# A change to a kernel

A Trainium2 kernel in Tile for eight cores. Each change is traced through the code before it is run; then its result is given, and at the end why.

## The inputs

From the reference program:

~~~python
kernel_name = 'mk_conv_preact_d2_conv_nhwc768_r2_94e408'
~~~

The reference program's inputs, by name, type and shape, before any split over the cores:

~~~text
x: bfloat16 [4, 32, 32, 384]
L0_conv_in_proj_w: bfloat16 [384, 384]
L0_conv_conv_w: bfloat16 [192, 1, 3, 3]
L0_conv_conv_b: bfloat16 [192]
L0_conv_x_proj_w: bfloat16 [4, 56, 192]
L0_conv_dt_projs_w: bfloat16 [4, 192, 24]
L0_conv_dt_projs_b: bfloat16 [4, 192]
L0_conv_A_logs: bfloat16 [768, 16]
L0_conv_Ds: bfloat16 [768]
L0_conv_out_norm_g: bfloat16 [192]
L0_conv_out_norm_b: bfloat16 [192]
L0_conv_out_proj_w: bfloat16 [384, 192]
L1_conv_w_qkv: bfloat16 [384, 1152]
L1_conv_b_qkv: bfloat16 [1152]
L1_conv_w_proj: bfloat16 [384, 384]
L1_conv_b_proj: bfloat16 [384]
L1_conv_rel_pos_h: bfloat16 [95, 32]
L1_conv_rel_pos_w: bfloat16 [95, 32]
~~~

## The kernel

This version passes the check below. Parts that the changes do not touch are left out, as marked.

~~~python
import ml_dtypes
import numpy as np
import concourse.bass as bass
import concourse.tile as tile
from concourse import mybir
from concourse.libnrt import PhysicalAddress, logical_to_physical_core_id
from concourse.replica_groups import get_dma_mask_from_physical
F32 = mybir.dt.float32
BF = mybir.dt.bfloat16
AF = mybir.ActivationFunctionType
ALU = mybir.AluOpType
AX = mybir.AxisListType
PSUM = bass.MemoryType.PSUM
GROUPS = [list(range(8))]
def input_shard_spec():
    return {
        "x": (("core_a", "core_b"), None, None, None),
        "L0_conv_dt_projs_w": (None, "hbm", None),
        "L0_conv_dt_projs_b": (None, "hbm"),
    }
def _np_consts():
    bf = ml_dtypes.bfloat16
# ... lines 23 to 59 left out
def kernel(tc, ins, outs):
    nc = tc.nc
    out = outs[0]
    V, S, G, T, Y = nc.vector, nc.scalar, nc.gpsimd, nc.tensor, nc.sync
# ... lines 64 to 68 left out
    with ExitStack() as es:
        P = es.enter_context(tc.tile_pool(name="pers", bufs=1))
        W = es.enter_context(tc.tile_pool(name="work", bufs=2))
        esC = ExitStack()
        C = esC.enter_context(tc.tile_pool(name="scanp", bufs=1))
        esA = ExitStack()
        A = esA.enter_context(tc.tile_pool(name="pa", bufs=1))
        PS = es.enter_context(tc.tile_pool(name="ps", bufs=1, space=PSUM))
        bigs = {}
        def big_pool(name, bufs):
            if "es" in bigs:
                bigs["es"].close()
            bigs["es"] = ExitStack()
            bigs["pool"] = bigs["es"].enter_context(tc.tile_pool(name=name, bufs=1, space=PSUM, reuse_waits="tile"))
            bigs["bufs"] = bufs
        big_pool("ps_a", 2)
        es.callback(lambda: bigs["es"].close())
        def big(name):
            return bigs["pool"].tile([128, 1024], F32, name=name, tag="big", bufs=bigs["bufs"])
        def small(name):
            return PS.tile([128, 512], F32, name=name, tag="small", bufs=3)
        def opst(name):
            return PS.tile([128, 512], F32, name=name, tag="ops", bufs=1)
        def mm(o, l, r, start=True, stop=True):
            return T.matmul(o, l, r, start=start, stop=stop)
        xtok = A.tile([128, 8, 384], BF, name="xtok")
# ... lines 95 to 97 left out
        ident = P.tile([128, 128], BF, name="ident")
        S.dma_start(out=ident[:], in_=consts["ident"][:])
        grp = P.tile([128, 3, 32], F32, name="grp")
        S.dma_start(out=grp[:], in_=consts["grp"][:])
        grpt = P.tile([32, 384], F32, name="grpt")
        S.dma_start(out=grpt[:], in_=consts["grpt"][:])
        w1 = A.tile([96, 2, 2, 384], BF, name="w1")
        wi = ins["L0_conv_in_proj_w"].rearrange("(g h p) c -> h p g c", g=2, h=2)
        cw = A.tile([96, 2, 9], BF, name="cw")
        cwv = ins["L0_conv_conv_w"].rearrange("d a y x -> d (a y x)")
        vecs = P.tile([96, 3, 2], BF, name="vecs")
        xpw = A.tile([112, 2, 2, 96], BF, name="xpw")
        xpv = ins["L0_conv_x_proj_w"].rearrange("k c d -> (k c) d").rearrange("(q m) d -> m q d", q=2)
        xpd = A.tile([24, 2, 4, 96], BF, name="xpd")
        wo = C.tile([128, 3, 2, 96], BF, name="wo")
        wov = ins["L0_conv_out_proj_w"].rearrange("(i p) d -> p i d", p=128)
        hs = ((0, half), (1, other))
        def vec_load(q, nm):
            for s, hv in hs:
                Y.dma_start(out=vecs[:, q, s:s + 1], in_=ins[nm].rearrange("(d o) -> d o", o=1)[bass.ds(hv * 96, 96), :])
        for s, hv in hs:
            Y.dma_start(out=w1[:, s, :, :], in_=wi[bass.ds(hv, 1), :, :, :])
        for s, hv in hs:
            Y.dma_start(out=cw[:, s, :], in_=cwv[bass.ds(hv * 96, 96), :])
        dtw = A.tile([96, 4, 24], BF, name="dtw")
        Y.dma_start(out=dtw[:], in_=ins["L0_conv_dt_projs_w"].rearrange("k d r -> d k r"))
        for s, hv in hs:
            Y.dma_start(out=xpd[:, s, :, :], in_=ins["L0_conv_x_proj_w"].rearrange("k c d -> c k d")[0:24, :, bass.ds(hv * 96, 96)])
        for s, hv in hs:
            Y.dma_start(out=xpw[:, :, s, :], in_=xpv[:, :, bass.ds(hv * 96, 96)])
        vec_load(0, "L0_conv_conv_b")
        dtb = A.tile([96, 4], BF, name="dtb")
        Y.dma_start(out=dtb[:], in_=ins["L0_conv_dt_projs_b"].rearrange("k d -> d k"))
        alog = A.tile([12, 4, 128], BF, name="alog")
        av = ins["L0_conv_A_logs"].rearrange("r n -> (r n)").rearrange("(k h j p) -> h j k p", k=4, h=2, j=12)
        Y.dma_start(out=alog[:], in_=av[bass.ds(half, 1), :, :, :])
        dsk = A.tile([96, 4], BF, name="dsk")
        dsv = ins["L0_conv_Ds"].rearrange("(k d) -> d k", k=4)
        Y.dma_start(out=dsk[:], in_=dsv[bass.ds(half * 96, 96), :])
        for s, hv in hs:
            Y.dma_start(out=wo[:, :, s, :], in_=wov[:, :, bass.ds(hv * 96, 96)])
        sel = P.tile([128, 184], BF, name="sel")
        S.dma_start(out=sel[:], in_=consts["sel"][:])
        mhalf = P.tile([128, 8], F32, name="mhalf")
        G.memset(mhalf[:], -0.5)
        pad = A.tile([96, 2, 34, 34], BF, name="pad")
        G.memset(pad[:], 0.0)
        def group_stats(bs, fill=None, work=()):
            mv = W.tile([128, 3, 2], F32, name="mv")
            for i in range(3):
                V.bn_aggr(mv[:, i, :], bs[:, i, :, :])
            m2 = W.tile([128, 3, 1], F32, name="m2")
            V.tensor_tensor(m2[:], mv[:, :, 0:1], mv[:, :, 0:1], ALU.mult)
            V.tensor_tensor(mv[:, :, 1:2], mv[:, :, 1:2], m2[:], ALU.add)
            gp = opst("gp")
            for i in range(3):
                mm(gp[0:32, 0:2], grp[:, i, :], mv[:, i, :], start=(i == 0), stop=(i == 2))
            for f in work:
                f()
            if fill is not None:
                warm(3, fill)
            gs = W.tile([32, 4], F32, name="gs")
            V.tensor_copy(gs[:, 0:2], gp[0:32, 0:2])
            V.tensor_tensor(gs[:, 2:3], gs[:, 0:1], gs[:, 0:1], ALU.mult)
            V.scalar_tensor_tensor(gs[:, 3:4], gs[:, 1:2], 1e-5, gs[:, 2:3], ALU.add, ALU.subtract)
            G.tensor_tensor(gs[:, 1:2], gs[:, 3:4], mhalf[0:32, 0:1], ALU.pow)
            V.scalar_tensor_tensor(gs[:, 2:3], gs[:, 0:1], -1.0, gs[:, 1:2], ALU.mult, ALU.mult)
            gb = opst("gb")
            for i in range(3):
                mm(gb[:, 2 * i:2 * i + 2], grpt[:, i * 128:(i + 1) * 128], gs[:, 1:3])
            if fill is not None:
                warm(2, fill)
            rs = W.tile([128, 3, 2], F32, name="rs")
            V.tensor_copy(rs[:], gb[:, 0:6].rearrange("p (a b) -> p a b", a=3))
            return rs
        xT = P.tile([128, 3, 1024], BF, name="xT")
        bs0 = W.tile([128, 3, 2, 6], F32, name="bs")
        for n in range(2):
            for c in range(3):
                pt = small("xps")
                for i in range(4):
                    mm(pt[:, i * 128:(i + 1) * 128], xtok[:, 4 * n + i, c * 128:(c + 1) * 128], ident[:])
                V.bn_stats(bs0[:, c, n, :], pt[:])
                S.copy(xT[:, c, n * 512:(n + 1) * 512], pt[:])
        H2 = (slice(0, 512), slice(512, 1024))
        xn = A.tile([128, 3, 1024], BF, name="xn")
        def warm(n, src):
            for _ in range(n):
                pt = small("warm")
                mm(pt[:], ident[:], src)
        w1T = A.tile([128, 3, 2, 2, 96], BF, name="w1T")
        dg = A.tile([96, 2, 9, 96], BF, name="dg")
        dtT = A.tile([24, 4, 96], BF, name="dtT")
        MT = A.tile([96, 2, 4, 96], BF, name="MT")
        xpB = C.tile([96, 2, 4, 8, 16], BF, name="xpB")
        xpC = C.tile([96, 2, 4, 8, 16], BF, name="xpC")
        Acol = C.tile([128, 48], F32, name="Acol")
        dsum = A.tile([96, 1], F32, name="dsum")
        dsd = C.tile([96, 96], BF, name="dsd")
        cwf = A.tile([96, 9], F32, name="cwf")
        perm = P.tile([128, 128], BF, name="perm")
        woT = P.tile([96, 2, 384], BF, name="woT")
        def tr_w1(c):
            pt = small("w1t")
            for g in range(4):
                mm(pt[:, g * 96:(g + 1) * 96], w1[:, g // 2, g % 2, c * 128:(c + 1) * 128], ident[0:96, 0:96])
            S.copy(w1T[:, c, :, :, :], pt[:, 0:384].rearrange("p (a b c) -> p a b c", a=2, b=2))
        def diag(s):
            G.tensor_tensor(dg[:, s, :, :], ident[0:96, 0:96].unsqueeze(1).broadcast_to([96, 9, 96]),
                            cw[:, s, :].unsqueeze(2).broadcast_to([96, 9, 96]), ALU.mult)
        def tr_dt():
            pt = small("dtt")
            for k in range(4):
                mm(pt[0:24, k * 96:(k + 1) * 96], dtw[:, k, :], ident[0:96, 0:96])
            S.copy(dtT[:], pt[0:24, 0:384].rearrange("p (k d) -> p k d", k=4))
        def tr_mt(s):
            pt = small("mt")
            for k in range(4):
                mm(pt[0:96, k * 96:(k + 1) * 96], xpd[:, s, k, :], dtT[:, k, :])
            S.copy(MT[:, s, :, :], pt[0:96, 0:384].rearrange("p (k d) -> p k d", k=4))
        def tr_bc(s):
            pt = small("xpt")
            for q in range(2):
                mm(pt[0:96, q * 112:(q + 1) * 112], xpw[:, q, s, :], ident[0:112, 0:112])
            pv = pt[0:96, 0:224].rearrange("p (k c) -> p k c", k=4)
            S.copy(xpB[:, s, :, :, :], pv[:, :, 24:40].unsqueeze(2).broadcast_to([96, 4, 8, 16]))
            S.copy(xpC[:, s, :, :, :], pv[:, :, 40:56].unsqueeze(2).broadcast_to([96, 4, 8, 16]))
        def tr_a():
            pt = small("alt")
            for k in range(4):
                mm(pt[:, 12 * k:12 * k + 12], alog[:, k, :], ident[0:12, 0:12])
            V.tensor_scalar(Acol[:], pt[:, 0:48], 80.0, None, ALU.min)
        xc = C.tile([96, 2, 1024], BF, name="xc")
        xcc = C.tile([96, 2, 1024], BF, name="xcc")
        gsz = P.tile([96, 2, 1024], BF, name="gsz")
        bsz = P.tile([96, 2, 1024], BF, name="bsz")
        delta = C.tile([96, 4, 1024], BF, name="delta")
        du = C.tile([96, 4, 1024], BF, name="du")
        Br, Cr = {}, {}
        def in_proj(s, g, n):
            pt = small(f"ip{g}")
            for c in range(3):
                mm(pt[0:96, :], w1T[:, c, s, g, :], xn[:, c, H2[n]], start=(c == 0), stop=(c == 2))
            return pt
        def bc_rep(k, which, p, eng):
            src = xc if k % 2 == 0 else xcc
            wt, store = ((xpB, Br), (xpC, Cr))[which]
            if p == 0 and k % 2 == 0:
                store[k // 2] = C.tile([128, 2, 2, 512], BF, name="BC"[which] + "r", bufs=2)
            pt = (small if k < 2 else opst)(f"bc{k}")
            for s in range(2):
                mm(pt[:], wt[:, s, k, :, :].rearrange("p a b -> p (a b)"), src[:, s, p::2], start=(s == 0), stop=(s == 1))
            if eng is S:
                S.copy(store[k // 2][:, k % 2, p, :], pt[:])
            else:
                V.tensor_copy(store[k // 2][:, k % 2, p, :], pt[:])
        E = mybir.EngineType
        with tc.manual_schedule(engines={E.Activation, E.DVE, E.PE, E.Pool}):
# ... lines 256 to 275 left out
            acc = A.tile([96, 16, 32], F32, name="acc")
# ... lines 277 to 283 left out
            def xcc_copy(s):
                V.tensor_copy(xcc[:, s, :].rearrange("p (w h) -> p w h", w=32), xc[:, s, :].rearrange("p (h w) -> p w h", w=32))
# ... lines 286 to 299 left out
            def dt_proj(k):
                src = xc if k % 2 == 0 else xcc
                pt = big(f"dt{k}")
                for p in range(2):
                    for s in range(2):
                        mm(pt[0:96, H2[p]], MT[:, s, k, :], src[:, s, p::2], start=(s == 0), stop=(s == 1))
                S.activation(delta[:, k, :], pt[0:96, :], AF.Softplus, bias=dtb[:, k:k + 1])
            def du_mul(k):
                src = xc if k % 2 == 0 else xcc
                (V if k < 1 else G).tensor_tensor(du[:, k, :].rearrange("p (t m) -> p t m", t=2), delta[:, k, :].rearrange("p (t m) -> p t m", t=2),
                                                   src[:, 0, :].rearrange("p (m t) -> p t m", t=2), ALU.mult)
# ... lines 311 to 332 left out
        wq = P.tile([128, 3, 1152], BF, name="wq")
        bq = P.tile([128, 2, 6], BF, name="bq")
        wp = P.tile([128, 3, 384], BF, name="wp")
        ropeq = P.tile([128, 2, 512], BF, name="ropeq")
        ropek = P.tile([128, 2, 1024], BF, name="ropek")
        kext = P.tile([128, 12, 1024], BF, name="kext")
        relp = P.tile([64, 2, 4, 32], BF, name="relp")
        bvc = P.tile([128, 3], BF, name="bvc")
        bpr = P.tile([1, 384], BF, name="bpr")
        qext = P.tile([128, 12, 512], BF, name="qext")
        wqs = P.tile([128, 3, 2, 128], BF, name="wqs")
        cen = P.tile([96, 2, 96], BF, name="cen")
        def const_loads():
            D = Y.dma_start
# ... lines 347 to 380 left out
        one1 = P.tile([1, 128], BF, name="one1")
        G.memset(one1[:], 1.0)
        onec = P.tile([96, 1], BF, name="onec")
        G.memset(onec[:], 1.0)
        bpv = P.tile([1, 384], BF, name="bpv")
        rt = P.tile([128, 128], BF, name="rt")
# ... lines 387 to 405 left out
        def wqs_work():
            for i in range(3):
                wv = wq[:, i, 0:768].rearrange("p (b c m t) -> p b c m t", b=2, c=3, t=2)
                ws = wqs[:, i, :, :].rearrange("p b (m t) -> p b m t", t=2)
                for t in range(2):
                    S.copy(ws[:, :, :, t], wv[:, :, 0, :, 1 - t])
                yield
        def gate_work():
            for s in range(2):
                S.activation(gsz[:, s, :], gsz[:, s, :], AF.Silu)
            for s in range(2):
                S.activation(bsz[:, s, :], gsz[:, s, :], AF.Identity, scale=gcol[:, 2 + s:3 + s])
                S.activation(gsz[:, s, :], gsz[:, s, :], AF.Identity, scale=gcol[:, s:s + 1])
        gcol = C.tile([96, 4], F32, name="gcol")
        spread = C.tile([96, 1536], BF, name="spread")
        Y.dma_start(out=spread[:], in_=consts["spread"][:])
        hb = [C.tile([128, 2, 514], BF, name=f"hb{i}") for i in range(3)]
# ... lines 423 to 425 left out
        one16 = C.tile([16, 96], BF, name="one16")
        G.memset(one16[:], 1.0)
        yy = P.tile([96, 2, 512], BF, name="yy")
        scr = P.tile([1, 1], F32, name="scr")
        big_pool("ps_b", 1)
        yps = [bigs["pool"].tile([128, 512], F32, name=f"yps{p}") for p in range(2)]
        for p in range(2):
            mm(yps[p][0:96, :], dsd[:], xc[:, 0, p::2], start=True, stop=False)
        def y_acc(k, p, lhs, rhs, stop=False):
            if k % 2 == 0:
                mm(yps[p][0:96, :], lhs, rhs, start=False, stop=stop)
                return
            rv = rhs.rearrange("p (a b h) -> p b h a", a=16, b=2)
            yv = [t_[0:96, :].rearrange("p (h q a) -> p q h a", h=16, q=2) for t_ in yps]
            for b in range(2):
                mm(yv[b][:, p, :, :], lhs, rv[:, b, :, :], start=False, stop=stop)
        esA.close()
        esW = ExitStack()
        WA = esW.enter_context(tc.tile_pool(name="wa", bufs=2, reuse_waits="tile"))
        side, wside, loads = side_work(), wqs_work(), const_loads()
        E = mybir.EngineType
        NB = 24
        st = {}
        def where(b):
            dr, j = b // 12, b % 12
            F, L = (0, 1) if dr == 0 else (1, 0)
            return dr, j, F, L
        def load(b, part=None):
            dr, j, F, L = where(b)
            if part == 1:
                r = slice(8 * j, 8 * j + 8)
                Y.dma_start(out=st[b]["dur"][:], in_=du[r, 2 * dr:2 * dr + 2, :].unsqueeze(1).broadcast_to([8, 16, 2, 1024]))
                return
            dtr = WA.tile([128, 2, 1024], BF, name="dtr", bufs=2)
            dur = WA.tile([128, 2, 1024], BF, name="dur", bufs=2)
            r = slice(8 * j, 8 * j + 8)
            for t_, src in ((dtr, delta), (dur, du))[:1 if part == 0 else 2]:
                Y.dma_start(out=t_[:], in_=src[r, 2 * dr:2 * dr + 2, :].unsqueeze(1).broadcast_to([8, 16, 2, 1024]))
            st[b] = dict(dtr=dtr, dur=dur)
        def decay(b):
            dr, j, F, L = where(b)
            d = st[b]
            ds = big("dsum")
            for t in range(2):
                for p in range(2):
                    mm(ds[:, H2[t]], spread[:, 128 * j:128 * j + 128], delta[:, 2 * dr + t, H2[p]], start=(p == 0), stop=(p == 1))
            a = WA.tile([128, 2, 2, 512], BF, name="a", bufs=3)
            ap = WA.tile([128, 2, 512], F32, name="ap", bufs=3)
            for t in range(2):
                c = 12 * (2 * dr + t) + j
                S.activation(a[:, t, :, :].rearrange("p a b -> p (a b)"), d["dtr"][:, t, :], AF.Exp, scale=Acol[:, c:c + 1])
            for t in range(2):
                c = 12 * (2 * dr + t) + j
                S.activation(ap[:, t, :], ds[:, H2[t]], AF.Exp, scale=Acol[:, c:c + 1])
            d.update(a=a, ap=ap)
        def inject(b):
            dr, j, F, L = where(b)
            d = st[b]
            db = WA.tile([128, 2, 2, 512], BF, name="db", bufs=3)
            dv = d["dur"][:].rearrange("p t (a m) -> p t a m", a=2)
            for t in range(2):
                (V if b == 0 or (b == 1 and t == 0) else G).tensor_tensor(db[:, t, :, :], dv[:, t, :, :], Br[dr][:, t, :, :], ALU.mult)
            d.update(db=db)
        def fold(b):
            dr, j, F, L = where(b)
            d = st[b]
            t1 = WA.tile([128, 2, 512], BF, name="t1", bufs=2)
            V.tensor_tensor(t1[:], d["a"][:, :, L, :], d["db"][:, :, F, :], ALU.mult)
            bps = []
            for t in range(2):
                bp = small("bp")
                mm(bp[:], ident[:], t1[:, t, :], start=True, stop=False)
                mm(bp[:], ident[:], d["db"][:, t, L, :], start=False, stop=True)
                bps.append(bp)
            d["bp"] = bps
        def cross(b):
            dr, j, F, L = where(b)
            d = st[b]
            cfa = WA.tile([128, 2, 512], BF, name="cfa", bufs=2)
            V.tensor_tensor(cfa[:], d["a"][:, :, F, :], Cr[dr][:, :, F, :], ALU.mult)
            d["cfa"] = cfa
        def scan(b):
            dr, j, F, L = where(b)
            d = st[b]
            h = hb[b % 3]
            for t in range(2):
                o, x0, x1_ = h[:, t, 1:513], d["ap"][:, t, :], d["bp"][t][:]
                if dr == 0:
                    V.tensor_tensor_scan(o, x0, x1_, 0.0, ALU.mult, ALU.add)
                else:
                    V.tensor_tensor_scan(o[:, ::-1], x0[:, ::-1], x1_[:, ::-1], 0.0, ALU.mult, ALU.add)
        def emit_y(b):
            dr, j, F, L = where(b)
            d = st.pop(b)
            h = hb[b % 3]
            pv_ = slice(0, 512) if dr == 0 else slice(2, 514)
            g1 = WA.tile([128, 2, 512], BF, name="g1", bufs=2)
            g2 = WA.tile([128, 2, 512], BF, name="g2", bufs=2)
            V.tensor_tensor(g1[:], h[:, :, 1:513], Cr[dr][:, :, L, :], ALU.mult)
            V.tensor_tensor(g2[:], d["cfa"][:], h[:, :, pv_], ALU.mult)
            w = sel[:, 88 - 8 * j:184 - 8 * j]
            end = b == NB - 1
            for t, q, gg in ((1, L, g1), (1, F, g2), (0, L, g1), (0, F, g2)) if end else ((1, L, g1), (0, L, g1), (1, F, g2), (0, F, g2)):
                y_acc(2 * dr + t, q, w, gg[:, t, :], stop=end and t == 0)
                if end and t == 0:
                    (S.copy if q == L else V.tensor_copy)(yy[:, q, :], yps[q][0:96, :])
            if end:
                S.activation(scr[:], mhalf[0:1, 0:1], AF.Exp)
        dct = {}
        def direct_a(k):
            F = k // 2
            cb = WA.tile([16, 512], BF, name="cb", bufs=1)
            V.tensor_tensor(cb[:], Br[k // 2][0:16, k % 2, F, :], Cr[k // 2][0:16, k % 2, F, :], ALU.mult)
            dct[k] = opst("cb_ps")
            mm(dct[k][0:96, :], one16[:], cb[:])
        def direct_b(k):
            F = k // 2
            tm = WA.tile([96, 512], BF, name="tm", bufs=1)
            V.tensor_tensor(tm[:], dct[k][0:96, :], du[:, k, H2[F]], ALU.mult)
            y_acc(k, F, ident[0:96, 0:96], tm[:])
        with tc.manual_schedule(engines={E.Activation, E.DVE, E.PE, E.SP, E.Pool}):
# ... lines 547 to 558 left out
            inject(1)
            for b in range(NB):
                if b >= 1:
                    for _ in range(2):
                        next(loads, None)
                if b + 3 < NB:
                    load(b + 3)
                if b + 2 < NB:
                    inject(b + 2)
                if b == 1:
                    for s in range(2):
                        G.tensor_scalar(gcol[:, s:s + 1], vecs[:, 1, s:s + 1], 1.0 / 192, None, ALU.mult)
                        G.tensor_copy(gcol[:, 2 + s:3 + s], vecs[:, 2, s:s + 1])
                scan(b)
                if b + 1 < NB:
                    fold(b + 1)
                    cross(b + 1)
                if b + 2 < NB:
                    decay(b + 2)
                emit_y(b)
                if b < 8:
                    bc_rep(2 + b // 2 % 2, b // 4, b % 2, S)
                elif b < 12 or 14 <= b < 18:
                    i = b - 8 if b < 12 else b - 10
                    (direct_b if i % 2 else direct_a)(i // 2)
                else:
                    next(side, None)
                if b in (14, 15, 16):
                    next(wside)
                if b == NB - 2:
                    gate_work()
            for _ in side:
# ... lines 591 to 596 left out
        B = es.enter_context(tc.tile_pool(name="pb", bufs=1, reuse_waits="tile"))
        WB = es.enter_context(tc.tile_pool(name="wb", bufs=2, reuse_waits="tile"))
        vext = B.tile([128, 8, 12, 33], BF, name="vext")
        G.memset(vext[:, :, :, 32:33], 1.0)
        yo = B.tile([96, 2, 512], BF, name="yo")
# ... lines 602 to 606 left out
                mask = get_dma_mask_from_physical(arm.pa.phys, d)
                cc.remote_dma(yo[:], yy[:], remote_sem=cc.sems[0], pid=pa.pnc, routing_id=pa.rid, dma_engine_mask=mask)
                cc.wait_inc(cc.sems[0], bin(mask).count("1"), acquire=[yo[:]])
        man = tc.manual_schedule(engines={E.Activation, E.DVE, E.PE, E.Pool, E.SP})
        man.__enter__()
        bdh = B.tile([128, 16, 4, 32], BF, name="bdh")
        bdw = B.tile([128, 32, 4, 32], BF, name="bdw")
        V.memset(bdh[:], 0.0)
        V.memset(bdw[:], 0.0)
        for hh in range(4):
            r = slice(32 * hh, 32 * hh + 32)
            for dst, n, o, blk in ((bdh, 16, 31, (hh + 1) % 4), (bdw, 32, 64 + 31, (hh + 2) % 4)):
                b = rt[r, o:o + 1]
                V.tensor_copy(dst[r, :, blk, :], bass.AP(b.tensor, b.offset, [b.ap[0], [1, n], [-1, 32]]))
        x1 = B.tile([128, 3, 1024], BF, name="x1")
        x1q = B.tile([128, 3, 512], BF, name="x1q")
        bs1 = W.tile([128, 3, 2, 6], F32, name="bs")
        yg = B.tile([96, 2, 1024], BF, name="yg")
        yc = B.tile([96, 2, 1024], BF, name="yc")
        sq = B.tile([96, 2, 1024], BF, name="sq")
        def tok(t_, n):
            return t_[:, :, n * 256:(n + 1) * 256].rearrange("c p m -> c m p")
        ycp = [big(f"yc{n}") for n in range(2)]
        for n in range(2):
            for s in range(2):
                mm(ycp[n][0:96, H2[s]], cen[:, s, :], tok(yy, n), start=True, stop=False)
        warm(2, xT[:, 2, H2[1]])
        for n in range(2):
            for s in range(2):
                mm(ycp[n][0:96, H2[s]], cen[:, 1 - s, :], tok(yo, n), start=False, stop=True)
        vp = opst("vp")
        rp = None
        rstb = []
        xps_ = {}
        def x1_base(n, i):
            xps_[n, i] = (x1b[:, H2[i]] if i < 2 else opst("x1o")[:]) if n else small("x1p")[:]
            mm(xps_[n, i], ident[:], xT[:, i, H2[n]], start=True, stop=False)
            for s in range(2):
                mm(xps_[n, i], woT[:, s, i * 128:(i + 1) * 128], bsz[:, s, H2[n]], start=False, stop=False)
        def x1_gate(n, i):
            for s in range(2):
                mm(xps_[n, i], woT[:, s, i * 128:(i + 1) * 128], yg[:, s, H2[n]], start=False, stop=(s == 1))
        def x1_evac(n, i):
            S.copy(x1[:, i, H2[n]], xps_[n, i])
        for n in range(2):
            for s in range(2):
                S.activation(sq[:, s, H2[n]], ycp[n][0:96, H2[s]], AF.Square, scale=1.0 / 192)
            for s in range(2):
                V.tensor_tensor(yc[:, s, H2[n]], ycp[n][0:96, H2[s]], gsz[:, s, H2[n]], ALU.mult)
            if n == 0:
                x1_base(0, 0)
            for i in range(4):
                for s in range(2):
                    c0 = n * 512 + i * 128
                    mm(vp[:, 4 * n + i:4 * n + i + 1], sq[:, s, c0:c0 + 128], onec[:], start=(s == 0), stop=(s == 1))
            rstd = W.tile([128, 4], F32, name="rstd")
            V.tensor_scalar(rstd[:], vp[:, 4 * n:4 * n + 4], 1.0 / 192, 1e-5, ALU.mult, ALU.add)
            rb = W.tile([128, 4], BF, name="rstb")
            G.tensor_tensor(rb[:], rstd[:], mhalf[:, 0:4], ALU.pow)
            rstb.append(rb)
            if n == 0:
                x1_base(0, 1)
        x1_base(0, 2)
        rp = big("rp")
        for n in range(2):
            for i in range(4):
                mm(rp[0:96, n * 512 + i * 128:n * 512 + (i + 1) * 128], rstb[n][:, i:i + 1].broadcast_to([128, 96]), ident[:])
            if n == 0:
                x1b = big("x1b")
                x1_base(1, 0)
                x1_base(1, 1)
            for s in range(2):
                V.tensor_tensor(yg[:, s, H2[n]], yc[:, s, H2[n]], rp[0:96, H2[n]], ALU.mult)
        x1_base(1, 2)
        for n in range(2):
            for i in range(3):
                x1_gate(n, i)
        for n in range(2):
            for i in range(3):
                V.bn_stats(bs1[:, i, n, :], xps_[n, i])
                if n == 0:
                    x1_evac(n, i)
        for i in range(3):
            x1_evac(1, i)
        warm(4, xT[:, 2, H2[1]])
        rs1 = group_stats(bs1, xT[:, 2, H2[1]])
        x2 = B.tile([128, 3, 1024], BF, name="x2")
        x2q = B.tile([128, 3, 512], BF, name="x2q")
        for i in range(3):
            V.tensor_scalar(x2q[:, i, :], x1[:, i, bass.ds(half * 512, 512)], rs1[:, i, 0:1], rs1[:, i, 1:2], ALU.mult, ALU.add)
        for i in range(3):
            V.tensor_scalar(x2[:, i, H2[0]], x1[:, i, H2[0]], rs1[:, i, 0:1], rs1[:, i, 1:2], ALU.mult, ALU.add)
            S.activation(x2[:, i, H2[1]], x1[:, i, H2[1]], AF.Identity, scale=rs1[:, i, 0:1], bias=rs1[:, i, 1:2])
        G.tensor_copy(x1q[:], x1[:, :, bass.ds(half * 512, 512)])
        def qkv_group(g):
            def proj(a, w, x):
                pt = small("qk")
                for i in range(3):
                    mm(pt[:], w[:, i, :], x[:, i, :], start=(i == 0), stop=(i == 2))
                return pt
            def rope(n, w, b, x, tab, first):
                o = WB.tile([128, n], BF, name=f"m{n}0"), WB.tile([128, n], BF, name=f"m{n}1")
                for c0 in range(0, n, 512):
                    r = slice(c0, c0 + 512)
                    p0 = proj(0, wq[:, :, w:w + 128], x[:, :, r])
                    if g == 0:
                        V.scalar_tensor_tensor(o[0][:, r], p0[:], bq[:, 0, b:b + 1], tab[:, 0, r], ALU.add, ALU.mult)
                        p1 = proj(0, wqs[:, :, b // 3, :], x[:, :, r])
                        V.scalar_tensor_tensor(o[1][:, r], p1[:], bq[:, 1, b:b + 1], tab[:, 1, r], ALU.add, ALU.mult)
                        yield o
                    else:
                        e = WB.tile([128, 512], BF, name="raw")
                        S.activation(e[:], p0[:], AF.Identity, bias=bq[:, 0, b:b + 1])
                        yield o
                        p1 = small("qks")
                        mm(p1[:], perm[:], e[:])
                        V.tensor_tensor(o[0][:, r], e[:], tab[:, 0, r], ALU.mult)
                        V.tensor_tensor(o[1][:, r], p1[:], tab[:, 1, r], ALU.mult)
                        yield o
            for qm in rope(512, g * 128, g, x2q, ropeq, True):
                yield
            qst = WB.tile([128, 3, 512], BF, name="qst")
            V.tensor_tensor(qst[:, 0, :], qm[0][:], qm[1][:], ALU.add)
            for hh in range(4):
                r = slice(32 * hh, 32 * hh + 32)
                if g == 0:
                    G.tensor_copy(qext[r, hh, :], qst[r, 0, :])
                else:
                    G.dma_start(out=qext[r, 4 * g + hh, :], in_=qst[r, 0, :])
            yield
            def rel_send(part, hs_):
                for hh in hs_:
                    r = slice(32 * hh, 32 * hh + 32)
                    Y.dma_start(out=qext[r, 4 * g + (hh - part) % 4, :], in_=qst[r, part, :])
            def rel_h():
                rh = (small if g else opst)("rh")
                for h in range(16):
                    mm(rh[:, h * 32:(h + 1) * 32], bdh[:, h, :, :].rearrange("p a b -> p (a b)"), qst[:, 0, h * 32:(h + 1) * 32])
                if g:
                    S.copy(qst[:, 1, :], rh[:])
                return rh
            def rel_w(rh):
                rw = small("rw")
                qv = qst[:, 0, :].rearrange("p (h w) -> p w h", w=32)
                for w in range(32):
                    mm(rw[:, w * 16:(w + 1) * 16], bdw[:, w, :, :].rearrange("p a b -> p (a b)"), qv[:, w, :])
                rv = rw[:, 0:512].rearrange("p (w h) -> p w h", h=16)
                if g:
                    S.copy(qst[:, 2, :].rearrange("p (h w) -> p w h", w=32), rv)
                    return
                for hh in range(4):
                    r = slice(32 * ((hh + 1) % 4), 32 * ((hh + 1) % 4) + 32)
                    S.copy(qext[r, hh, :], rh[r, 0:512])
                    r = slice(32 * ((hh + 2) % 4), 32 * ((hh + 2) % 4) + 32)
                    S.copy(qext[r, hh, :].rearrange("p (h w) -> p w h", w=32), rv[r])
            for t, km in enumerate(rope(1024, 384 + g * 128, 3 + g, x2, ropek, False)):
                if g == 0 and t == 1:
                    rel_w(rel_h())
                elif g and t == 0:
                    rh = rel_h()
                elif g and t == 1:
# ... lines 768 to 782 left out
        def v_work():
            for tk in range(8):
                pt = small("vps")
                for i in range(3):
                    mm(pt[:, 0:384], x2[:, i, tk * 128:(tk + 1) * 128], wq[:, i, 768:1152], start=(i == 0), stop=(i == 2))
                S.copy(vext[:, tk, :, 0:32], pt[:, 0:384].rearrange("p (h d) -> p h d", h=12))
                yield
        for _ in qkv_group(0):
            pass
        vw = v_work()
        CH = [(0, 2), (2, 1), (3, 1)]
# ... lines 794 to 797 left out
        NS = len(steps)
        every = [B.tile([128, 8, n, 384], BF, name=f"every{c}") for c, (_, n) in enumerate(CH)]
        fin = [B.tile([128, n, 384], BF, name=f"fin{c}") for c, (_, n) in enumerate(CH)]
        osu = B.tile([128, 4, 12, 33], F32, name="osu")
        oTs = B.tile([128, 3, 4, 128], BF, name="oTs")
        prs = {}
        def row_max(s, i):
            hd, qt = steps[s][i]
            pt = big("sqk")
            for u in range(2):
                mm(pt[:, u * 512:(u + 1) * 512], qext[:, hd, qt * 128:(qt + 1) * 128], kext[:, hd, u * 512:(u + 1) * 512])
            mx = WB.tile([128, 1], BF, name="mx", bufs=6)
            V.tensor_reduce(mx[:], pt[:], AX.X, ALU.max, negate=True)
            mr = 32 * ((hd + 3) % 4)
            Y.dma_start(out=qext[mr:mr + 1, hd, qt * 128:(qt + 1) * 128], in_=mx[:])
        def expo(s, j):
            (h0, q0), (h1, q1) = steps[s]
            if j == 0:
                prs[s] = WB.tile([128, 8, 256], BF, name="pr", bufs=3)
            pt = small("sps")
            for u in range(2):
                kt = slice((2 * j + u) * 128, (2 * j + u + 1) * 128)
                if h0 == h1:
                    mm(pt[:, u * 256:(u + 1) * 256], kext[:, h0, kt], qext[:, h0, q0 * 128:q0 * 128 + 256])
                else:
                    for v, (hd, qt) in enumerate(steps[s]):
                        mm(pt[:, u * 256 + v * 128:u * 256 + v * 128 + 128], kext[:, hd, kt], qext[:, hd, qt * 128:qt * 128 + 128])
            S.activation(prs[s][:, 2 * j:2 * j + 2, :], pt[:].rearrange("p (a b) -> p a b", a=2), AF.Exp)
        ops_t = {}
        def pv(s, i):
            (h0, q0), (h1, q1) = steps[s]
            if i == 0:
                ops_t[s] = opst("ops")
            hd = steps[s][i][0]
            for kt in range(8):
                mm(ops_t[s][:, i * 33:(i + 1) * 33], prs[s][:, kt, i * 128:(i + 1) * 128], vext[:, kt, hd, :], start=(kt == 0), stop=(kt == 7))
            if i == 1:
                S.copy(osu[:, q0:q1 + 1, h0:h1 + 1, :].rearrange("p q h d -> p (q h) d") if h0 != h1 else osu[:, q0:q1 + 1, h0, :],
                       ops_t[s][:, 0:66].rearrange("p (a b) -> p a b", a=2))
        ov = out.rearrange("b h w c -> (b h w) c").rearrange("(r a p) c -> p r a c", r=8, p=128)
        def norm(q0, n, g, fast=False):
            hs_ = slice(4 * g, 4 * g + 4)
            rc = WB.tile([128, n, 4, 1], F32, name="rc")
            V.reciprocal(rc[:], osu[:, q0:q0 + n, hs_, 32:33])
            if not fast:
                yield
            osb = WB.tile([128, n, 128], BF, name="osb")
            V.tensor_tensor(osb[:].rearrange("p a (h d) -> p a h d", h=4), osu[:, q0:q0 + n, hs_, 0:32], rc[:].broadcast_to([128, n, 4, 32]), ALU.mult)
            yield
            if not fast:
                yield
            pt = small("oT")
            for a in range(n):
                mm(pt[:, a * 128:(a + 1) * 128], osb[:, a, :], ident[:])
            (V.tensor_copy if fast else S.copy)(oTs[:, g, q0:q0 + n, :].rearrange("p a b -> p (a b)"), pt[:, 0:n * 128])
            yield
        fps = {}
        def proj_base(qt):
            fps[qt] = small("fp")
            mm(fps[qt][:, 0:384], one1[:], bpv[:], start=True, stop=False)
            for i in range(3):
                mm(fps[qt][:, i * 128:(i + 1) * 128], x1q[:, i, qt * 128:(qt + 1) * 128], ident[:], start=False, stop=False)
            for g in range(2):
                mm(fps[qt][:, 0:384], oTs[:, g, qt, :], wp[:, g, :], start=False, stop=False)
        def proj_end(c, a):
            qt = CH[c][0] + a
            mm(fps[qt][:, 0:384], oTs[:, 2, qt, :], wp[:, 2, :], start=False, stop=True)
            S.copy(fin[c][:, a, :], fps[qt][:, 0:384])
        def send(c):
            with tc.collective(replica_groups=GROUPS, shared_outs=[every[c][:]], sems=1, stream=f"gather{c}") as cc:
                for arm in tc.SwitchCoreId([mybir.EngineType.Pool], n=128):
                    l = arm.logical
                    r = l % 8
                    phys = [logical_to_physical_core_id(l - r + i, arm.node_id_4, trn_type="TRN2") for i in range(8)]
                    if r:
                        pa = PhysicalAddress.from_phys(phys[0])
                        mask = get_dma_mask_from_physical(arm.pa.phys, phys[0])
                        cc.remote_dma(every[c][:, r, :, :], fin[c][:], remote_sem=cc.sems[0], pid=pa.pnc, routing_id=pa.rid, dma_engine_mask=mask)
                    else:
                        cc.wait_entry_barrier(synchronizes=[every[c][:]])
                        n = sum(bin(get_dma_mask_from_physical(phys[i], phys[0])).count("1") for i in range(1, 8))
                        cc.wait_inc(cc.sems[0], n, acquire=[every[c][:]])
        def write(c):
            a0, n = CH[c]
            last = c == len(CH) - 1
            Y.dma_start(out=ov[:, 0, a0:a0 + n, :], in_=fin[c][:])
            for a in range(n):
                for i, (r0, r1) in enumerate(((1, 5), (5, 8))):
                    (S if last and i else Y).dma_start(out=ov[:, r0:r1, a0 + a, :], in_=every[c][:, r0:r1, a, :])
        def finish(c):
            q0, n = CH[c]
            yield from norm(q0, n, 2, c > 0)
            for a in range(n):
                proj_base(q0 + a)
                proj_end(c, a)
                yield
            send(c)
            yield
            if c:
                write(c)
        def chain(*gens):
            for g_ in gens:
                yield from g_
        sched = {0: lambda: qkv_group(1), 4: lambda: qkv_group(2), 8: lambda: chain(norm(0, 2, 0), norm(2, 2, 0)),
                 13: lambda: norm(0, 2, 1), 17: lambda: finish(0), 21: lambda: norm(2, 2, 1), 23: lambda: finish(1)}
        side = vw
        for s in range(-2, NS):
            if s in sched:
                for _ in side:
                    pass
                side = sched[s]()
            if s in (8, 9, 10):
                G.memset(every[s - 8][:, 1:8, :, :], 0.0)
            if s == NS - 2:
                write(0)
            for i in range(2):
                if s + 2 < NS:
                    row_max(s + 2, i)
                if 0 <= s:
                    expo(s, 2 * i)
                    expo(s, 2 * i + 1)
                if s >= 1:
                    pv(s - 1, i)
                next(side, None)
                if s < 0:
                    next(side, None)
        for _ in side:
            pass
        proj_base(3)
        for i in range(2):
            pv(NS - 1, i)
        for _ in norm(3, 1, 2, True):
            pass
        proj_end(2, 0)
        man.__exit__(None, None, None)
        send(2)
        write(2)
~~~

## The check

Each version is built for the chip and then run in the instruction-level simulator with its race detector on. The run must end, and the outputs must be finite and agree with the reference within bounds. A version can fail by a data race, a semaphore race, a deadlock, NaN or inf, wrong values, a read of memory that it has not written, or a refusal by the build. The simulator fills memory that was never written with NaN and refuses most reads of bytes that still belong to an earlier tile. Tile gives a tile its slot at its first write; tiles of one tag take their slots in the order in which the code first writes them, while other ready work may be reordered; a deadlock over slots is found when the kernel is built. The race detector takes semaphore waits and drains, with what follows from them, as order. Queue order serves between TensorE's matmuls and transposes, except in the row-tile case below; on another engine it does not order a compute instruction's write after an earlier compute instruction's read, whatever the distance. It also counts as data races, when nothing orders them, two engines on one PSUM bank and 32-partition quadrant, reads included; two matmuls from different row tiles of one tiling mode into one bank and quadrant; and two Pool instructions in which different Q7 cores both read or both write the same 16 partitions, the cores being counted from each operand's start partition. A wait on an engine's compute instruction covers its earlier compute instructions. Most reads of SBUF or PSUM bytes last written under another tensor's name are refused, padding included.

## Change 1, to the kernel above

~~~diff
--- before.py
+++ after.py
@@ -142,7 +142,7 @@
         G.memset(mhalf[:], -0.5)
         pad = A.tile([96, 2, 34, 34], BF, name="pad")
         G.memset(pad[:], 0.0)
-        def group_stats(bs, fill=None, work=()):
+        def group_stats(bs, fill=None, work=(), work2=(), work3=()):
             mv = W.tile([128, 3, 2], F32, name="mv")
             for i in range(3):
                 V.bn_aggr(mv[:, i, :], bs[:, i, :, :])
@@ -161,10 +161,16 @@
             V.tensor_tensor(gs[:, 2:3], gs[:, 0:1], gs[:, 0:1], ALU.mult)
             V.scalar_tensor_tensor(gs[:, 3:4], gs[:, 1:2], 1e-5, gs[:, 2:3], ALU.add, ALU.subtract)
             G.tensor_tensor(gs[:, 1:2], gs[:, 3:4], mhalf[0:32, 0:1], ALU.pow)
+            for f in work2:
+                f()
+            if fill is not None:
+                warm(3, fill)
             V.scalar_tensor_tensor(gs[:, 2:3], gs[:, 0:1], -1.0, gs[:, 1:2], ALU.mult, ALU.mult)
             gb = opst("gb")
             for i in range(3):
                 mm(gb[:, 2 * i:2 * i + 2], grpt[:, i * 128:(i + 1) * 128], gs[:, 1:3])
+            for f in work3:
+                f()
             if fill is not None:
                 warm(2, fill)
             rs = W.tile([128, 3, 2], F32, name="rs")
@@ -502,7 +508,11 @@
             dr, j, F, L = where(b)
             d = st[b]
             cfa = WA.tile([128, 2, 512], BF, name="cfa", bufs=2)
-            V.tensor_tensor(cfa[:], d["a"][:, :, F, :], Cr[dr][:, :, F, :], ALU.mult)
+            if b % 3 == 2 and b < NB - 2:
+                for t, e in ((0, V), (1, G)):
+                    e.tensor_tensor(cfa[:, t, :], d["a"][:, t, F, :], Cr[dr][:, t, F, :], ALU.mult)
+            else:
+                V.tensor_tensor(cfa[:], d["a"][:, :, F, :], Cr[dr][:, :, F, :], ALU.mult)
             d["cfa"] = cfa
         def scan(b):
             dr, j, F, L = where(b)
@@ -613,11 +623,12 @@
         bdw = B.tile([128, 32, 4, 32], BF, name="bdw")
         V.memset(bdh[:], 0.0)
         V.memset(bdw[:], 0.0)
-        for hh in range(4):
+        def rel_diag(hh, which):
             r = slice(32 * hh, 32 * hh + 32)
-            for dst, n, o, blk in ((bdh, 16, 31, (hh + 1) % 4), (bdw, 32, 64 + 31, (hh + 2) % 4)):
-                b = rt[r, o:o + 1]
-                V.tensor_copy(dst[r, :, blk, :], bass.AP(b.tensor, b.offset, [b.ap[0], [1, n], [-1, 32]]))
+            dst, n, o, blk = ((bdh, 16, 31, (hh + 1) % 4), (bdw, 32, 64 + 31, (hh + 2) % 4))[which]
+            b = rt[r, o:o + 1]
+            V.tensor_copy(dst[r, :, blk, :], bass.AP(b.tensor, b.offset, [b.ap[0], [1, n], [-1, 32]]))
+        rel_jobs = [lambda hh=hh, w=w: rel_diag(hh, w) for hh in range(4) for w in range(2)]
         x1 = B.tile([128, 3, 1024], BF, name="x1")
         x1q = B.tile([128, 3, 512], BF, name="x1q")
         bs1 = W.tile([128, 3, 2, 6], F32, name="bs")
@@ -651,10 +662,6 @@
         for n in range(2):
             for s in range(2):
                 S.activation(sq[:, s, H2[n]], ycp[n][0:96, H2[s]], AF.Square, scale=1.0 / 192)
-            for s in range(2):
-                V.tensor_tensor(yc[:, s, H2[n]], ycp[n][0:96, H2[s]], gsz[:, s, H2[n]], ALU.mult)
-            if n == 0:
-                x1_base(0, 0)
             for i in range(4):
                 for s in range(2):
                     c0 = n * 512 + i * 128
@@ -664,8 +671,11 @@
             rb = W.tile([128, 4], BF, name="rstb")
             G.tensor_tensor(rb[:], rstd[:], mhalf[:, 0:4], ALU.pow)
             rstb.append(rb)
+            for s in range(2):
+                V.tensor_tensor(yc[:, s, H2[n]], ycp[n][0:96, H2[s]], gsz[:, s, H2[n]], ALU.mult)
             if n == 0:
-                x1_base(0, 1)
+                x1_base(0, 0)
+        x1_base(0, 1)
         x1_base(0, 2)
         rp = big("rp")
         for n in range(2):
@@ -689,7 +699,7 @@
         for i in range(3):
             x1_evac(1, i)
         warm(4, xT[:, 2, H2[1]])
-        rs1 = group_stats(bs1, xT[:, 2, H2[1]])
+        rs1 = group_stats(bs1, xT[:, 2, H2[1]], rel_jobs[:3], rel_jobs[3:5], rel_jobs[5:])
         x2 = B.tile([128, 3, 1024], BF, name="x2")
         x2q = B.tile([128, 3, 512], BF, name="x2q")
         for i in range(3):
@@ -853,16 +863,20 @@
             yield
         fps = {}
         def proj_base(qt):
-            fps[qt] = small("fp")
+            fps[qt] = (small if qt < 2 else big)("fp")
             mm(fps[qt][:, 0:384], one1[:], bpv[:], start=True, stop=False)
             for i in range(3):
                 mm(fps[qt][:, i * 128:(i + 1) * 128], x1q[:, i, qt * 128:(qt + 1) * 128], ident[:], start=False, stop=False)
             for g in range(2):
                 mm(fps[qt][:, 0:384], oTs[:, g, qt, :], wp[:, g, :], start=False, stop=False)
+        def bases():
+            for qt in (2, 3):
+                proj_base(qt)
+                yield
         def proj_end(c, a):
             qt = CH[c][0] + a
             mm(fps[qt][:, 0:384], oTs[:, 2, qt, :], wp[:, 2, :], start=False, stop=True)
-            S.copy(fin[c][:, a, :], fps[qt][:, 0:384])
+            (V.tensor_copy if c == 1 else S.copy)(fin[c][:, a, :], fps[qt][:, 0:384])
         def send(c):
             with tc.collective(replica_groups=GROUPS, shared_outs=[every[c][:]], sems=1, stream=f"gather{c}") as cc:
                 for arm in tc.SwitchCoreId([mybir.EngineType.Pool], n=128):
@@ -884,22 +898,22 @@
             for a in range(n):
                 for i, (r0, r1) in enumerate(((1, 5), (5, 8))):
                     (S if last and i else Y).dma_start(out=ov[:, r0:r1, a0 + a, :], in_=every[c][:, r0:r1, a, :])
-        def finish(c):
-            q0, n = CH[c]
-            yield from norm(q0, n, 2, c > 0)
-            for a in range(n):
-                proj_base(q0 + a)
-                proj_end(c, a)
-                yield
-            send(c)
-            yield
-            if c:
-                write(c)
+        def finish():
+            yield from norm(0, 2, 2)
+            for a in range(2):
+                proj_base(a)
+                yield
+                proj_end(0, a)
+            send(0)
+        def hold(n, g_):
+            for _ in range(n):
+                yield
+            yield from g_
         def chain(*gens):
             for g_ in gens:
                 yield from g_
         sched = {0: lambda: qkv_group(1), 4: lambda: qkv_group(2), 8: lambda: chain(norm(0, 2, 0), norm(2, 2, 0)),
-                 13: lambda: norm(0, 2, 1), 17: lambda: finish(0), 21: lambda: norm(2, 2, 1), 23: lambda: finish(1)}
+                 13: lambda: norm(0, 2, 1), 16: lambda: hold(1, finish()), 20: lambda: hold(1, chain(norm(2, 2, 1, True), bases())), 23: lambda: norm(2, 1, 2, True)}
         side = vw
         for s in range(-2, NS):
             if s in sched:
@@ -923,12 +937,14 @@
                     next(side, None)
         for _ in side:
             pass
-        proj_base(3)
+        proj_end(1, 0)
         for i in range(2):
             pv(NS - 1, i)
+        send(1)
         for _ in norm(3, 1, 2, True):
             pass
         proj_end(2, 0)
         man.__exit__(None, None, None)
         send(2)
+        write(1)
         write(2)
~~~

### Trace

1. The diff by hunk.
 - `group_stats` gains `work2`, `work3` and one more `warm(3, fill)` (tag `small`, PE).
 - `cross(b)` for `b % 3 == 2 and b < NB - 2` writes `cfa[:, 0]` on V and `cfa[:, 1]` on G (pool `WA`, 2 slots).
 - The `bdh`/`bdw` diagonal copies become `rel_diag`, eight entries in `rel_jobs`, called inside the second `group_stats`.
 - In the centring loop the `yc` products move behind `rstd`/`rb`, and `x1_base(0, 0)`, `x1_base(0, 1)` move later.
 - `proj_base` takes `big` for qt 2 and 3; `bases()` is new; `proj_end` copies on V for c = 1.
 - `finish()` serves only chunk 0; `hold` is new; `sched` keys 17, 21, 23 become 16, 20, 23.
 - The tail calls `proj_end(1, 0)` and `send(1)` after the loop, and `write(1)` after the manual schedule.

2. `group_stats`. Does the extra `warm(3, fill)` starve a slot? Each `warm` tile is one matmul into `small` and is never read, so its release depends only on that matmul. `gp` lives in `ops`; `gb = opst("gb")` needs `gp` released, and its reader `V.tensor_copy(gs[:, 0:2], gp[0:32, 0:2])` stands before the added block. In the second call, the three `x1p` tiles were read by `x1_evac(0, i)` and `bn_stats` beforehand, so `small` is free. The first call lies in omitted lines; its new parameters default to empty, and the warm is added there only if that call passes a `fill`.

3. `rel_jobs`. Are all eight diagonals written before the first read? The list has 4 × 2 = 8 entries, taken as `[:3]` (0,1,2), `[3:5]` (3,4), `[5:]` (5,6,7): each once. The lambda binds `hh=hh, w=w`, so late binding does not bite. The memsets of both tiles stay ahead. The sources run 31+15 = 46 down to 0 for `bdh` and 95+31 = 126 down to 64 for `bdw`, inside the 128 columns of `rt`. Source and destination share the partition slice `r`.

4. `cross` on Pool. Operands `a`, `Cr`, `cfa` are SBUF bf16, start at partition 0 and span 128, so GpSimd may take them and each Q7 core stays on its own 16 partitions. The affected b are 2, 5, 8, 11, 14, 17, 20.
 Trip b = 2, issued in iteration 1: `a(2)` came from `decay(2)` in iteration 0. The G order is `inject(3)`, the `gcol` operations, then the `cfa` half. `cfa(2)` takes the slot of `cfa(0)`, last read by `V.tensor_tensor(g2[:], d["cfa"][:], ...)` in `emit_y(0)`, iteration 0.
 Could G write before that V read ends? Both halves are accesses of one tile, whose slot is handed over only on the release of `cfa(0)`, which depends on all accessors; Tile generates the cross-engine wait for G as well.
 Trip b = 14, iteration 13: `Cr[1]` was filled by `bc_rep(2..3, 1, ...)` at iterations 4 to 7. Trip b = 20, iteration 19: same shape.
 Is the new G read of `a` covered when the slot is reused? `a` has 3 slots; `decay(b+2)` takes the slot of `a(b-1)`, whose `cross` was issued in iteration b-2, and the release now includes G. `emit_y` needs both halves, an ordinary RAW. Every wait points to an instruction earlier in program order, so no cycle forms among the engines.

5. The centring loop. PE order is now vp(0), `x1_base(0,0)`, vp(1), `x1_base(0,1)`, `x1_base(0,2)`, rp. `small` holds at most three `x1p` tiles and nothing else takes `small` until `x1_evac(0, i)`.
 V order is rstd(0), yc(0), rstd(1), yc(1). `rp = big("rp")` needs `ycp[0]` released: readers are the `sq` squares on S and `yc(0)` on V, both earlier. `x1b` needs `yc(1)`, also earlier than `yg(0)` on V. `x1o` needs `vp` released by rstd(1).
 S and V both read a `ycp` bank, and the Trainium skill's PSUM page counts even read against read as a collision. The order S then V in the program stays, and Tile's bank tracker serialises two engines on one bank of a tensor. That holds for `vp` too, written by PE in n = 1 after the V read of n = 0.

6. The steps list is left out, as is the place that sets the final `big` pool. Two `ycp` tiles live together show at least two `big` slots. The old keys are consistent with 24 steps: group 1 of q 0,1 done by 12, group 2 of q 0,1 as steps 12–15, group 1 of q 2,3 as steps 16–19, then q 2 in 20–21 and q 3 in 22–23. The exact list stays unseen.

7. `sched[16]`: does the normalisation read `osu` before `pv(15, 1)` stores it? At s = 16, i = 0 the `next` meets the yield in `hold(1, ...)`. At i = 1, `pv(15, 1)` with its `S.copy(osu...)` comes first, then `V.reciprocal`. That order is exactly enough. s = 17 takes two yields of `norm`; s = 18 gives the `oTs` copy, then `proj_base(0)`; s = 19, i = 0 gives `proj_end(0,0)` and `proj_base(1)`; i = 1 gives `proj_end(0,1)` and `send(0)`.
 While `fp` is held, two `sps` tiles are made per half-step, each released by its `Exp`; three slots are enough even in strict rotation. `write(0)` at s = 22 follows `send(0)`. No `row_max` DMA stands behind it on SP, since s + 2 = 24.

8. `sched[20]`: s = 20, i = 0 holds; i = 1 follows `pv(19, 1)` and issues `rc` and `osb` for q 2,3 of group 1. s = 21, i = 0: `oT` and the V copy to `oTs[:, 1, 2:4, :]`; i = 1: `proj_base(2)`; s = 22, i = 0: `proj_base(3)`.
 Do the two `fp` tiles in `big` block `row_max`? The last `row_max(23, 1)` is at s = 21, i = 1, and stands before that `next`. So `fp(2)` waits for the `tensor_reduce` of `row_max(23, 0)`, `fp(3)` for that of `row_max(23, 1)`; both V reads are already issued and no later `big` is asked for. Had a `row_max` followed, the slots would have run out; none does.
 Accumulation: `start=True` on columns 0:384 clears the first bank of that slot; nothing else starts a group in that bank until `stop=True`. Columns 0:384 fit one 2 KiB bank.

9. `sched[23]`: `norm(2, 1, 2, True)` reads steps 20–21, whose last `pv` is at s = 22. Its `oTs[:, 2, 2:3, :]` copy is at s = 23, i = 1. `proj_end(1, 0)` then reads it, and V copies PSUM to `fin[1]`, a legal direction. `pv(22)` meanwhile writes q = 3 of `osu`, disjoint from the q = 2 read. `norm(3, 1, 2)` comes after `pv(23, 1)`; `proj_end(2, 0)` uses `fps[3]`.

10. Tail. Is any chunk sent or written twice or not at all? `send` 0, 1, 2 and `write` 0, 1, 2 occur once each. `send(1)` follows its writer of `fin[1]`; G has no later work that another engine needs before `send(2)`. All cores take the streams in the order 0, 1, 2. `write(1)` depends on `every[1]` from `send(1)`, memset at s = 9. No tile grows, so space is unchanged.

11. Weighing. Nothing traced ends in a fault. The riskiest access is the early `osu` read under `hold(1, finish())`, closed by `pv(s - 1, i)` standing before `next(side, None)`; next comes `fp` in `big`, closed by `if s + 2 < NS`. What remains open is the unseen steps list and builder details of the V/G pair on `cfa`. The forecast is a pass.

Verdict before the run: it passes the check (chance of passing: 86 in 100).

### Result

The version passed the check.

## Why change 1 passed

A near version read memory that it had not written, or went out of bounds:

~~~text
concourse.bass_interp.WorkerFailure: Worker process crashed during simulation: 1 (exit code 1), 2 (exit code 1), 3 (exit code 1), 4 (exit code 1), 5 (exit code 1), 6 (exit code 1), 7 (exit code 1), 8 (exit code 1)
Worker 1 raised RuntimeError: Attempt to read data for sbuf tensor osu_2204 (id: 332) accessed memory that's potentially conflicting with
- ap_1494 (line 479, id: 276)
- a_1539 (line 478, id: 284)
~~~

From that version to this one:

~~~diff
--- before.py
+++ after.py
@@ -914,5 +914,5 @@
                 yield from g_
         sched = {0: lambda: qkv_group(1), 4: lambda: qkv_group(2), 8: lambda: chain(norm(0, 2, 0), norm(2, 2, 0)),
-                 13: lambda: norm(0, 2, 1), 16: lambda: hold(1, finish()), 20: lambda: chain(norm(2, 2, 1, True), bases()), 23: lambda: norm(2, 1, 2, True)}
+                 13: lambda: norm(0, 2, 1), 16: lambda: hold(1, finish()), 20: lambda: hold(1, chain(norm(2, 2, 1, True), bases())), 23: lambda: norm(2, 1, 2, True)}
         side = vw
         for s in range(-2, NS):
~~~

The passing version is most exposed where a normalisation starts in the very step whose `pv` completes its head group. `V.reciprocal(rc[:], osu[:, q0:q0 + n, hs_, 32:33])` needs all four heads of the group. `pv` stores into `osu` only under `if i == 1`, and inside step s it handles step s - 1.

By the norm calls in `sched` (the `steps` list is left out), group 1 of q 2 and 3 ends with step 19, so its last store comes in trip s = 20, i = 1. `hold(1, chain(norm(2, 2, 1, True), bases()))` spends the `next` of i = 0. The `next` of i = 1, which stands after `pv(19, 1)`, then issues the reciprocal. Tile orders that read after the store because the store comes first in the program.

The near version lacks only this `hold`. Its reciprocal is issued at s = 20, i = 0, before the last head is stored; no earlier write exists to wait for. Those bytes still carried the earlier tiles that the message names, `ap_1494` and `a_1539`. The message names `osu_2204` but no instruction; the reciprocal is the likely reader. The deciding rule, that most reads issued ahead of their write are refused where the bytes were last written under another tile's name, comes from the check and the message.

The trace in hindsight. The forecast was right. Step 8 decided it: "s = 20, i = 0 holds; i = 1 follows `pv(19, 1)`" is the very distance that the near version lacks. Step 7 made the same test for s = 16. Step 11 ranked the `hold(1, finish())` read as riskiest, the twin of the one that broke.



Step 6 inferred the `steps` list and the slots of `big`, and steps 7 to 9 rest on it. Step 2 rested on the unseen first call of `group_stats`. The result settles for the check the doubts left open in step 11, the steps list and the V and G halves of `cfa`; it settles nothing about the chip.

To carry over. When generators are rescheduled against a loop that fills a buffer piecemeal, count `next` calls to the first read and check that it is issued after the last store it needs, down to the half-step; a read issued first has no write to wait for.
